# A change to a kernel

A Trainium2 kernel in raw Bass. Each change is traced through the code before it is run; then its result is given, and at the end why.

## The inputs

From the reference program:

~~~python
kernel_name = 'mk_gnn_resnorm_d4_gnn_r32_14f152'
~~~

The reference program's inputs, by name, type and shape:

~~~text
x: float32 [3125, 96]
src: int32 [103125]
dst: int32 [103125]
edge_attr_96: float32 [103125, 96]
L0_gnn_W_self: float32 [96, 96]
L0_gnn_W_neigh: float32 [96, 96]
L0_gnn_b: float32 [96]
L1_gnn_Wq: float32 [96, 96]
L1_gnn_bq: float32 [96]
L1_gnn_Wk: float32 [96, 96]
L1_gnn_bk: float32 [96]
L1_gnn_We: float32 [96, 96]
L1_gnn_be: float32 [96]
L1_gnn_Wv: float32 [96, 96]
L1_gnn_bv: float32 [96]
L2_gnn_weight: float32 [96, 96]
L2_gnn_bias: float32 [96]
L3_gnn_W_lin: float32 [96, 96]
L3_gnn_b_lin: float32 [96]
L3_gnn_W_root: float32 [96, 96]
L3_gnn_b_root: float32 [96]
~~~

## The kernel

This version passes the check below. Parts that the changes do not touch are left out, as marked.

~~~python
# ... lines 1 to 8 stand in the diff
    H = 8
    HD = D // H
    NB = x_in.shape[0] // P
    NR = NB * P
    NT = src_in.shape[1]
    G = 5
    CG = 6
    CT = G * CG
    C = NT // CT
    HT = CT // 2
    KV_RING = 3
    USED0 = KV_RING + 1
# ... lines 21 to 27 stand in the diff
            return ctx.enter_context(nc.sbuf_tensor(name, shape, dt))
        def pb(name, shape, dt=fp32):
            return ctx.enter_context(nc.psum_tensor(name, shape, dt))
        def sem(name):
            return ctx.enter_context(nc.semaphore(name))
        kv_tab = nc.dram_tensor("kv_tab", [NR, 2 * D], fp32, kind="Internal").ap()
        q_tab = nc.dram_tensor("q_tab", [NR, 3 * D], bf16, kind="Internal").ap()
        t2_tab = nc.dram_tensor("t2_tab", [NR, D], fp32, kind="Internal").ap()
        t3_tab = nc.dram_tensor("t3_tab", [NR, D], fp32, kind="Internal").ap()
        WA = D + 1
        WT = D + H
        sums = {0: nc.dram_tensor("sum0", [NR, WA], fp32, kind="Internal").ap(),
                1: nc.dram_tensor("sum1", [NR, WT], fp32, kind="Internal").ap(),
                2: nc.dram_tensor("sum2", [NR, WA], fp32, kind="Internal").ap(),
                3: nc.dram_tensor("sum3", [NR, WA], fp32, kind="Internal").ap()}
        tables = {0: x_in, 2: t2_tab, 3: t3_tab}
        def rows(ap):
            return ap.rearrange("(b p) d -> p b d", p=P)
        ident = sb("ident", [P, P])
# ... lines 47 to 57 stand in the diff
        base0 = sb("base0", [P, C])
# ... lines 59 to 61 left out
        span_m = sb("span_m", [1, 1])
# ... lines 63 to 69 stand in the diff
        outdeg = sb("outdeg", [P, NB])
# ... lines 71 to 80 stand in the diff
        w_edge_t = sb("w_edge_t", [D + 1, D])
        w_gcn_t = sb("w_gcn_t", [D + 1, D])
        w_lr_t = sb("w_lr_t", [D + 1, 2 * D])
# ... lines 84 to 106 stand in the diff
        Q_ps = [bank[2], bank[3]]
        T_ps = [bank[4][:, :].bitcast(bf16), bank[5][:, :].bitcast(bf16)]
        acc = bank[6]
        N_t = [bank[0], bank[1]]
        N_o = [bank[2], bank[3]]
        s_in_x, s_in_e, s_in_w, s_zeroed = sem("in_x"), sem("in_e"), sem("in_w"), sem("zeroed")
        s_zeros = sem("zeros_ready")
        s_pool = sem("pool_step")
        s_ident = sem("ident_ready")
        s_identb = sem("identb_ready")
        s_prep = sem("prep_step")
# ... lines 118 to 123 stand in the diff
                n = f"L{k}_"
                self.idx_ready = [sem(n + f"idx_ready{i}") for i in range(2)]
                self.gathered = [sem(n + f"gathered{i}") for i in range(KV_RING)]
                self.used = sem(n + "used")
                self.oh_ready = sem(n + "onehot")
# ... lines 129 to 134 left out
        L = {k: Agg(k) for k in range(4)}
# ... lines 136 to 143 left out
        s_sqrt_in, s_sqrt = sem("sqrt_input"), sem("sqrt_done")
        s_kvq, s_t2, s_t3, s_final = sem("kvq_ready"), sem("t2_ready"), sem("t3_ready"), sem("final_ready")
        s_stored = sem("stored")
        s_waited = sem("waited")
        sums_whole = [sem(f"sums{k}_whole") for k in range(4)]
# ... lines 149 to 156 stand in the diff
        @block.sync
        def _(sp):
            sp.dma_start(dst_all[:, :], dst_in).then_inc(s_in_e, 16)
            sp.dma_start(src_all[:, :], src_in).then_inc(s_in_e, 16)
            sp.dma_start(xa[:, :, :], rows(x_in)).then_inc(s_in_x, 16)
            for t, w in ((w_self_t, w_self), (w_neigh_t, w_neigh), (w_kvq_t, w_kvq), (w_edge_t, w_edge),
                         (w_gcn_t, w_gcn), (w_lr_t, w_lin_root)):
                sp.dma_start(t[:, :], w).then_inc(s_in_w, 16)
# ... lines 165 to 171 stand in the diff
                sp.dma_start(idx[:, h, :], src_in[:, bass.ds(c * CT + h * HT, HT)]).then_inc(a.idx_ready[h], 16)
            def aggregate(k):
                a = L[k]
                with sp.Fori(0, npass) as p:
                    with sp.Fori(0, C) as c:
                        it = sp.snap(p * C + c)
                        for h in range(2):
# ... lines 179 to 184 stand in the diff
                        it = sp.snap(p * C + c)
# ... lines 186 to 189 left out
                        for g in range(CG):
# ... lines 191 to 193 left out
                            sp.dma_start(ea[0:D, g % KV_RING, :],
                                         ea_in[:, bass.ds(c * (CT * P) + g * (G * P), G * P)]
                                         ).then_inc(a.ea_ready[g % KV_RING], 16)
# ... lines 197 to 243 stand in the diff
                        it = pool.snap(p * C + c)
                        for g in range(CG):
                            h = g // (CG // 2)
                            if g % (CG // 2) == 0:
                                pool.wait_ge(a.idx_ready[h], (it + 1) * 16)
                            wait_alone(pool, a.used, it * CG + g + 2)
# ... lines 250 to 256 stand in the diff
                                b = pool.value_load(base_i[0:1, bass.ds(c, 1)], min_val=0, max_val=LAST_BASE)
                                add_window(a, k, w_sum, b, p * (C + 1) + c)
                    b = pool.value_load(base_i[0:1, C:C + 1], min_val=0, max_val=LAST_BASE)
                    add_window(a, k, w_sum, b, p * (C + 1) + C)
# ... lines 261 to 272 stand in the diff
                with act.Fori(0, NB // 2) as i:
                    for u in range(2):
                        n = i * 2 + (u + m * NB)
                        act.wait_ge(n_tr, n + 1)
                        for k, src in enumerate(ins):
                            last = nc.scalar.copy(xs[:, u, k * D:(k + 1) * D],
                                                  src[:, bass.ds(i * 2 + u, 1), 0:D].rearrange("p o d -> p (o d)"))
                        last.then_inc(n_staged, 1)
                    for u in range(2):
                        n = i * 2 + (u + m * NB)
                        act.wait_ge(n_tr, n + 3)
                        act.wait_ge(n_mm, n + 1)
                        w = len(ins) * P
                        nc.scalar.copy(xT[0:D, u, 0:w], N_t[u][0:D, 0:w]).then_inc(n_xT, 1)
            roots = [0]
            def root(ap):
# ... lines 289 to 296 stand in the diff
            with act.Fori(0, npass) as p:
                with act.Fori(0, C) as c:
# ... lines 299 to 302 left out
                    for g in range(CG):
# ... lines 304 to 308 left out
                        nc.scalar.copy(oh[:, u, :, :].rearrange("p g n -> p (g n)"),
                                       oh_b[:, u, :, :].rearrange("p g n -> p (g n)")).then_inc(a.oh32, 1)
                        act.wait_ge(a.sc, n + 1)
                        nc.scalar.activation(msg[:, u, :, D:WT], sc[:, u, :].rearrange("p (g h) -> p g h", h=H),
# ... lines 313 to 321 stand in the diff
            pe.wait_ge(s_ident, 1)
            pe.wait_ge(s_prep, 4)
            for m in range(2):
                last = nc.tensor.transpose(bank[m][0:C, 0:P], cmin[:, m * C:(m + 1) * C], ident[:, :])
            last.then_inc(s_prep_pe, 1)
            pe.wait_ge(s_prep, 8)
# ... lines 328 to 343 stand in the diff
                with pe.Fori(0, npass) as p:
                    with pe.Fori(0, C) as c:
                        it = pe.snap(p * C + c)
                        pe.wait_ge(a.flush_ready, p * (C + 1) + c + 1)
                        for g in range(CG):
                            r = g % KV_RING
# ... lines 350 to 356 stand in the diff
                pe.wait_ge(n_go, m + 1)
                with pe.Fori(0, NB // 2) as i:
                    for u in range(2):
                        n = i * 2 + (u + m * NB)
                        pe.wait_ge(n_staged, n + 1)
                        pe.wait_ge(n_xT, n + 1)
                        for k in range(len(widths)):
                            last = nc.tensor.transpose(N_t[u][0:D, k * P:(k + 1) * P], xs[:, u, k * D:(k + 1) * D],
                                                       ident[:, :])
                        last.then_inc(n_tr, 1)
                    for u in range(2):
                        n = i * 2 + (u + m * NB)
                        pe.wait_ge(n_xT, n + 3)
                        pe.wait_ge(n_ev, n + 1)
                        for k, (w, w_rows) in enumerate(widths):
# ... lines 372 to 378 stand in the diff
            a = A
            def segment(it, g):
# ... lines 381 to 383 left out
                for j in range(G):
                    last = nc.tensor.matmul(acc[:, 0:WT], oh[:, g % 2, j, :], msg[:, g % 2, j, :],
                                            start=(g == 0 and j == 0), stop=(g == CG - 1 and j == G - 1))
                last.then_inc(a.seg, 1)
            with pe.Fori(0, npass) as p:
                with pe.Fori(0, C) as c:
                    it = pe.snap(p * C + c)
                    for g in range(CG):
                        u, r, n = g % 2, g % KV_RING, it * CG + g
# ... lines 393 to 399 stand in the diff
                        pe.wait_ge(a.ohT_sb, n + 1)
                        for j in range(G):
                            last = nc.tensor.transpose(T_ps[u][:, j * P:(j + 1) * P], oh_b[:, u, j, :], ident_b[:, :])
                        last.then_inc(a.ohT_ps, 1)
# ... lines 404 to 410 left out
                        for j in range(G):
                            for part in range(3):
                                last = nc.tensor.matmul(Q_ps[u][:, j * D:(j + 1) * D], ohT[:, u, j, :],
                                                        q_win[:, part * D:(part + 1) * D],
# ... lines 415 to 424 stand in the diff
                def __init__(self, s, base=0):
                    self.s, self.n, self.base = s, 0, base
                def __call__(self, ins):
                    self.n += 1
# ... lines 429 to 441 stand in the diff
            dve.wait_ge(s_in_e, 32)
            prep(V.tensor_copy(dst_f[:, :], dst_all[:, :]))
# ... lines 444 to 456 left out
            prep(V.tensor_tensor(slot0[:, :].rearrange("p (c t) -> p c t", t=CT),
                                 dst_f[:, :].rearrange("p (c t) -> p c t", t=CT),
# ... lines 459 to 489 stand in the diff
                st = Steps(a.step)
                st(V.tensor_copy(slot[:, :], slot0[:, :]))
                st(V.tensor_copy(base_f[:, :], base0[0:1, :]))
# ... lines 493 to 506 stand in the diff
                dve.wait_ge(a.flushed, (p * (C + 1) + c + 1) * 16)
# ... lines 508 to 514 stand in the diff
                        it = dve.snap(p * C + c)
                        for g in range(CG):
                            dve.wait_ge(a.used, it * CG + g + KV_RING)
                            onehot(oh[:, g % 2, :, :], P, slot, c * CT + g * G).then_inc(a.oh_ready, 1)
                        dve.wait_ge(a.used, (it + 1) * CG + USED0)
                        copy_window(a, p, c, it, WA)
                    close_pass(k, p)
            roots = [0]
            def root(ins):
                roots[0] += 1
                ins.then_inc(s_sqrt_in, 1)
                dve.wait_ge(s_sqrt, roots[0])
# ... lines 527 to 536 left out
            def node(m, n_out, evict):
                with dve.Fori(0, NB // 2) as i:
                    for u in range(2):
                        dve.wait_ge(n_mm, i * 2 + (u + m * NB + 3))
                        evict(i * 2 + u, N_o[u]).then_inc(n_ev, 1)
                dve.wait_ge(n_ev, (m + 1) * NB + 2)
# ... lines 543 to 556 stand in the diff
            V.sem_inc(n_go, 1)
# ... lines 558 to 571 stand in the diff
                dve.wait_ge(a.gathered[r], (it * 2 + g // KV_RING + 1) * (16 * G))
                pr = prod[:, u, :].rearrange("p (g d) -> p g d", g=G)
                V.tensor_tensor(pr, kv[:, r, :, 0:D], E_ps[u][:, 0:G * D].rearrange("p (g d) -> p g d", g=G),
                                ALU.mult).then_inc(a.t1, 1)
# ... lines 576 to 585 left out
            def messages(it, g):
# ... lines 587 to 589 left out
                V.tensor_tensor(msg[:, u, :, 0:D].rearrange("p g (h d) -> p g h d", h=H),
                                kv[:, r, :, D:2 * D].rearrange("p g (h d) -> p g h d", h=H), w,
                                ALU.mult).then_inc(a.used, 1)
            def slots(it, c, g):
                n = it * CG + g
# ... lines 595 to 604 stand in the diff
                        if g:
# ... lines 606 to 610 left out
                    dve.wait_ge(a.seg, (it + 1) * CG + 2)
# ... lines 612 to 618 stand in the diff
            for h in range(H):
                st(V.tensor_tensor(agg[:, :, h * HD:(h + 1) * HD], agg[:, :, h * HD:(h + 1) * HD],
                                   agg[:, :, D + h:D + h + 1].broadcast_to([P, NB, HD]), ALU.mult))
            st(V.tensor_tensor(ya[:, :, :], agg[:, :, 0:D], xa[:, :, :], ALU.add))
# ... lines 623 to 639 stand in the diff
            st(V.tensor_tensor(ya[:, :, :], ya[:, :, :], xa[:, :, :], ALU.add))
            layer_norm(ya[:, :, :], xa[:, :, :])
            V.sem_inc(s_final, 1)
def kernel(x, src, dst, edge_attr_96, L0_gnn_W_self, L0_gnn_W_neigh, L0_gnn_b, L1_gnn_Wq, L1_gnn_bq, L1_gnn_Wk, L1_gnn_bk,
# ... lines 644 to 649 left out
    P, NR, NT, E, N = 128, 26 * 128, 810, 103125, 3125
# ... lines 651 to 675 left out
# ... lines 676 to 681 stand in the diff
~~~

## The check

Each version is built for the chip and then run in the instruction-level simulator with its race detector on. The run must end, and the outputs must be finite and agree with the reference within bounds. A version can fail by a data race, a semaphore race, a deadlock, NaN or inf, wrong values, a read of memory that it has not written, or a refusal by the build. The simulator fills memory that was never written with NaN and refuses most reads of bytes that still belong to an earlier tile.

## Change 1, to the kernel above

~~~diff
--- before.py
+++ after.py
@@ -1,8 +1,9 @@
 import concourse.bass as bass
 from concourse import mybir
 from contextlib import ExitStack
-def residual_gnn_kernel(nc, x_in, src_in, dst_in, ea_in, w_self, w_neigh, w_kvq, w_edge, w_gcn, w_lin_root, out):
+def residual_gnn_kernel(nc, x_in, src_in, dst_in, ea_in, w_self, w_neigh, w_kvq, w_edge, w_gcn, w_lin_root, out, n_nodes, n_edges):
     fp32, bf16, i32 = mybir.dt.float32, mybir.dt.bfloat16, mybir.dt.int32
+    fp16, u8 = mybir.dt.float16, mybir.dt.uint8
     ALU, ACT, AX = mybir.AluOpType, mybir.ActivationFunctionType, mybir.AxisListType.X
     P = 128
     D = 96
@@ -21,7 +22,13 @@
     QSCALE = float(HD) ** -0.5
     PAD_DST = 1 << 20
     LAST_BASE = NR - P
-    PASSES_MAX = (3125 - 1) // P + 1
+    PASSES_MAX = (n_nodes - 1) // P + 1
+    NH = (n_nodes + P - 1) // P
+    SW = 16
+    BT = 3
+    BC = NT // BT
+    KEYS = NH * SW
+    ACT_H = 15
     ctx = ExitStack()
     with ctx:
         def sb(name, shape, dt=fp32):
@@ -47,11 +54,22 @@
         ident_b = sb("ident_b", [P, P], bf16)
         iota_i = sb("iota_i", [P, P], i32)
         iota_f = sb("iota_f", [P, P])
+        key_i = sb("key_i", [P, KEYS], i32)
+        iota_h = sb("iota_h", [P, KEYS], fp16)
+        ones = sb("ones", [P, P])
+        zero_b = sb("zero_b", [P, P], bf16)
+        first_f = sb("first_f", [1, BC])
+        first_i = sb("first_i", [1, BC], i32)
+        degsum = sb("degsum", [P, 1])
+        bad_f = sb("bad_f", [1, 1])
+        bad_i = sb("bad_i", [1, 1], i32)
+        outpart = sb("outpart", [P, NH])
         src_all = sb("src_all", [P, NT], i32)
         dst_all = sb("dst_all", [P, NT], i32)
         dst_f = sb("dst_f", [P, NT])
         slot0 = sb("slot0", [P, NT])
         slot = sb("slot", [P, NT])
+        key = slot
         cmin = sb("cmin", [P, 2 * C])
         cred = sb("cred", [C, 2])
         cwide = sb("cwide", [C, 2, P])
@@ -63,7 +81,6 @@
         span_i = sb("span_i", [1, 1], i32)
         xa = sb("xa", [P, NB, D])
         ya = sb("ya", [P, NB, D])
-        za = sb("za", [P, NB, D])
         agg = sb("agg", [P, NB, WT])
         sq = agg[:, :, 0:D]
         stat = sb("stat", [P, 4, NB])
@@ -71,10 +88,23 @@
         indeg = sb("indeg", [P, NB])
         dinv_out = sb("dinv_out", [P, NB])
         dinv_in = sb("dinv_in", [P, NB])
-        kvq = sb("kvq", [P, NB, 3 * D])
-        qs = sb("qs", [P, NB, 3 * D], bf16)
-        r3 = kvq[:, :, D:2 * D]
-        t3 = kvq[:, :, 0:D]
+        parts = sb("parts", [P, NB, 3 * D + 2], bf16)
+        MID, LOW, HIGH, ONE = 0, D, 2 * D, 3 * D
+        counts = sb("counts", [P, NH, NH * P], u8)
+        area = sb("area", [P, NB * 3 * D])
+        kvq = area[:, :].rearrange("p (b d) -> p b d", d=3 * D)
+        at = 0
+        def carve(n):
+            nonlocal at
+            at += n
+            return area[:, at - n:at]
+        kv = carve(KV_RING * G * 2 * D).rearrange("p (r g d) -> p r g d", r=KV_RING, g=G)
+        oh = carve(2 * G * P).rearrange("p (u g n) -> p u g n", u=2, g=G)
+        ea = carve(KV_RING * G * P).rearrange("p (r n) -> p r n", r=KV_RING)
+        prod = carve(2 * G * D).rearrange("p (u n) -> p u n", u=2)
+        r3 = area[:, (KV_RING * 2 * D + 2 * P) * G:][:, 0:NB * D].rearrange("p (b d) -> p b d", d=D)
+        block_b = area[:, 0:NH * P].bitcast(bf16).rearrange("p (u h n) -> p u h n", u=2, h=NH)
+        key_oh = area[:, 0:BT * KEYS].bitcast(bf16).rearrange("p (u t n) -> p u t n", u=2, t=BT)
         w_self_t = sb("w_self_t", [D + 1, D])
         w_neigh_t = sb("w_neigh_t", [D, D])
         w_kvq_t = sb("w_kvq_t", [D + 1, 3 * D])
@@ -84,23 +114,14 @@
         xs = sb("xs", [P, 2, 2 * D])
         xT = sb("xT", [D + 1, 2, 2 * P])
         idx = sb("idx", [P, 2, HT], i32)
-        kv = sb("kv", [P, KV_RING, G, 2 * D])
-        xg = sb("xg", [P, KV_RING, G, WA])
-        ea = sb("ea", [D + 1, KV_RING, G * P])
-        oh = sb("oh", [P, 2, G, P])
         oh_b = sb("oh_b", [P, 2, G, P], bf16)
         ohT = sb("ohT", [P, 2, G, P], bf16)
         q_land = sb("q_land", [P, 3 * D], bf16)
         q_win = sb("q_win", [P, 3 * D], bf16)
-        prod = sb("prod", [P, 2, G * D])
         sc = sb("sc", [P, 2, G * H])
         msg = sb("msg", [P, 2, G, WT])
         flush = sb("flush", [P, WT])
-        zeros = sb("zeros", [P, NB * WT])
-        lo_i = sb("lo_i", [P, NT], i32)
-        hi_i = sb("hi_i", [P, NT], i32)
         lo_f = sb("lo_f", [P, NT])
-        hi_f = sb("hi_f", [P, NT])
         oh_hi = sb("oh_hi", [P, 2, G, NB], bf16)
         bank = [pb(f"bank{i}", [P, 512]) for i in range(8)]
         E_ps = [bank[0], bank[1]]
@@ -118,6 +139,15 @@
         s_prep_pe = sem("prep_transposed")
         s_base = sem("bases_ready")
         s_deg_oh, s_deg_mm = sem("deg_onehot"), sem("deg_summed")
+        b_clear, b_oh, b_mm, b_fix, b_wr = (sem("counts_clear"), sem("window_onehot"), sem("window_summed"),
+                                            sem("window_joined"), sem("window_written"))
+        d_go, d_cv, d_ca, d_mm, d_ea, d_st, d_ev = (sem("dense_parts"), sem("dense_block_dve"), sem("dense_block_act"),
+                                              sem("dense_product"), sem("dense_high_part"), sem("dense_mid_part"), sem("dense_evicted"))
+        s_degsum, s_total, s_bad = sem("degree_sums"), sem("total"), sem("bad_known")
+        s_outdeg = sem("outdeg_step")
+        d_parts = sem("dense_dve_step")
+        deg_step = sem("outdeg_dve_step")
+        s_tab2, s_tab3 = sem("t2_stored"), sem("t3_stored")
         block = ctx.enter_context(nc.Block())
         class Agg:
             def __init__(self, k):
@@ -149,8 +179,11 @@
         sums_loaded = [sem(f"sums{k}_loaded") for k in range(4)]
         def passes(eng):
             eng.wait_ge(s_base, 1)
-            span = eng.value_load(span_i[0:1, 0:1], min_val=0, max_val=3124)
+            span = eng.value_load(span_i[0:1, 0:1], min_val=0, max_val=n_nodes - 1)
             return eng.snap(span // P + 1, min_val=1, max_val=PASSES_MAX)
+        def load_bad(eng):
+            eng.wait_ge(s_bad, 1)
+            return eng.value_load(bad_i[0:1, 0:1], min_val=0, max_val=1)
         def wait_alone(eng, s, value):
             eng.wait_ge(s, value)
             eng.sem_inc(s_waited, 1)
@@ -165,7 +198,8 @@
             sp.wait_ge(s_zeros, 1)
             for k in range(4):
                 w = sums[k].shape[1]
-                sp.dma_start(sums[k].rearrange("(p b) d -> p (b d)", p=P), zeros[:, 0:NB * w]).then_inc(s_zeroed, 16)
+                sp.dma_start(sums[k].rearrange("(p b) d -> p (b d)", p=P),
+                             agg[:, :, :].rearrange("p b d -> p (b d)")[:, 0:NB * w]).then_inc(s_zeroed, 16)
             npass = passes(sp)
             def load_idx(a, it, c, h):
                 sp.wait_ge(a.used, it * CG + h * (CG // 2) + 1)
@@ -179,6 +213,7 @@
                             load_idx(a, it, c, h)
             def attention():
                 a = A
+                sp.wait_ge(a.go, 2)
                 with sp.Fori(0, npass) as p:
                     wait_alone(sp, a.pass_ready, p + 1)
                     with sp.Fori(0, C) as c:
@@ -197,47 +232,52 @@
             def load_sums(k, w):
                 sp.wait_ge(sums_whole[k], 1)
                 sp.dma_start(agg[:, :, 0:w], rows(sums[k])).then_inc(sums_loaded[k], 16)
-            aggregate(0)
-            load_sums(0, WA)
+            bad = load_bad(sp)
+            with sp.If(bad):
+                aggregate(0)
+                load_sums(0, WA)
             sp.wait_ge(s_kvq, 1)
             sp.dma_start(rows(kv_tab), kvq[:, :, 0:2 * D]).then_inc(s_stored, 16)
-            sp.dma_start(rows(q_tab), qs[:, :, :]).then_inc(s_stored, 16)
+            sp.dma_start(rows(q_tab), parts[:, :, 0:3 * D]).then_inc(s_stored, 16)
             sp.wait_ge(s_stored, 32)
             sp.sem_inc(L[1].go, 1)
             attention()
             load_sums(1, WT)
-            sp.wait_ge(s_t2, 1)
-            sp.dma_start(rows(t2_tab), ya[:, :, :]).then_inc(s_stored, 16)
-            sp.wait_ge(s_stored, 48)
-            sp.sem_inc(L[2].go, 1)
-            aggregate(2)
-            load_sums(2, WA)
-            sp.wait_ge(s_t3, 1)
-            sp.dma_start(rows(t3_tab), t3).then_inc(s_stored, 16)
+            with sp.If(bad):
+                sp.wait_ge(s_t2, 1)
+                sp.dma_start(rows(t2_tab), ya[:, :, :]).then_inc(s_tab2, 16)
+                sp.wait_ge(s_tab2, 16)
+                sp.sem_inc(L[2].go, 1)
+                aggregate(2)
+                load_sums(2, WA)
+            with sp.If(bad):
+                sp.wait_ge(s_t3, 1)
+                sp.dma_start(rows(t3_tab), ya[:, :, :]).then_inc(s_tab3, 16)
+                sp.wait_ge(s_tab3, 16)
+                sp.sem_inc(L[3].go, 1)
+                aggregate(3)
+                load_sums(3, WA)
+            sp.wait_ge(s_final, 1)
+            full = n_nodes // P
+            sp.dma_start(out[0:full * P, :].rearrange("(b p) d -> p b d", p=P), xa[:, 0:full, :]).then_inc(s_stored, 16)
+            sp.dma_start(out[full * P:n_nodes, :], xa[0:n_nodes - full * P, full, :]).then_inc(s_stored, 16)
             sp.wait_ge(s_stored, 64)
-            sp.sem_inc(L[3].go, 1)
-            aggregate(3)
-            load_sums(3, WA)
-            sp.wait_ge(s_final, 1)
-            full = 3125 // P
-            sp.dma_start(out[0:full * P, :].rearrange("(b p) d -> p b d", p=P), xa[:, 0:full, :]).then_inc(s_stored, 16)
-            sp.dma_start(out[full * P:3125, :], xa[0:3125 - full * P, full, :]).then_inc(s_stored, 16)
-            sp.wait_ge(s_stored, 96)
         @block.gpsimd
         def _(pool):
             nc.gpsimd.memset(ident[:, :], 0.0).then_inc(s_pool, 1)
             nc.gpsimd.iota(iota_i[:, :], [[1, P]], base=0, channel_multiplier=0).then_inc(s_pool, 1)
-            pool.wait_ge(s_pool, 2)
+            nc.gpsimd.iota(key_i[:, :], [[1, KEYS]], base=0, channel_multiplier=0).then_inc(s_pool, 1)
+            pool.wait_ge(s_pool, 1)
             nc.gpsimd.affine_select(out=ident[:, :], in_=ident[:, :], compare_op=ALU.not_equal, fill=1.0, base=0,
                                     pattern=[[-1, P]], channel_multiplier=1).then_inc(s_ident, 1)
+            nc.gpsimd.memset(counts[:, :, :].rearrange("p h n -> p (h n)").bitcast(i32), 0).then_inc(b_clear, 1)
             npass = passes(pool)
             def add_window(a, k, w, b, n):
                 pool.wait_ge(a.flush_ready, n + 1)
                 pool.dma_start(sums[k][bass.ds(b, P), :], flush[:, 0:w], accum_op=ALU.add).then_inc(a.flushed, 16)
-            def run(k, table, ring, w_row, w_sum):
+            def run(k, table, w_row, w_sum):
                 a = L[k]
-                if k:
-                    pool.wait_ge(a.go, 1)
+                pool.wait_ge(a.go, 2 if k else 1)
                 with pool.Fori(0, npass) as p:
                     wait_alone(pool, a.pass_ready, p + 1)
                     with pool.Fori(0, C) as c:
@@ -250,7 +290,7 @@
                             for j in range(G):
                                 col = (g % (CG // 2)) * G + j
                                 pool.indirect_dma_start(
-                                    ring[:, g % KV_RING, j, 0:w_row], None, table,
+                                    kv[:, g % KV_RING, j, 0:w_row], None, table,
                                     bass.IndirectOffsetOnAxis(ap=idx[:, h, col:col + 1], axis=0)
                                     ).then_inc(a.gathered[g % KV_RING], 16)
                             if g == 2:
@@ -261,12 +301,40 @@
                 pool.wait_ge(a.flushed, npass * (16 * (C + 1)))
                 nc.gpsimd.sem_inc(sums_whole[k], 1)
             pool.wait_ge(s_zeroed, 64)
-            run(0, x_in, xg, D, WA)
-            run(1, kv_tab, kv, 2 * D, WT)
-            run(2, t2_tab, xg, D, WA)
-            run(3, t3_tab, xg, D, WA)
+            bad = load_bad(pool)
+            with pool.If(bad):
+                run(0, x_in, D, WA)
+            run(1, kv_tab, 2 * D, WT)
+            with pool.If(bad):
+                run(2, t2_tab, D, WA)
+            with pool.If(bad):
+                run(3, t3_tab, D, WA)
         @block.scalar
         def _(act):
+            act.wait_ge(b_clear, 1)
+            act.wait_ge(b_oh, 1)
+            with act.Fori(0, BC // 2) as i:
+                for u in range(2):
+                    c = i * 2 + u
+                    first = act.value_load(first_i[0:1, bass.ds(c, 1)], min_val=0, max_val=n_nodes)
+                    act.wait_ge(b_fix, c + 1)
+                    nc.scalar.copy(counts[:, :, bass.ds(first, SW)],
+                                   bank[u][:, 0:KEYS].rearrange("p (h n) -> p h n", n=SW)).then_inc(b_wr, 1)
+            def dense(m):
+                def convert(b, u):
+                    act.wait_ge(d_mm, b + (m * NH + 1))
+                    nc.scalar.copy(block_b[:, u, 0:ACT_H, :], counts[:, 0:ACT_H, bass.ds(b * P, P)]).then_inc(d_ca, 1)
+                def evict(b, u):
+                    act.wait_ge(d_mm, b + (m * NH + 3))
+                    nc.scalar.copy(agg[:, bass.ds(b, 1), 0:WA].rearrange("p o d -> p (o d)"),
+                                   N_o[u][:, HIGH:HIGH + WA]).then_inc(d_ea, 1)
+                act.wait_ge(d_go, m + 1)
+                convert(0, 0)
+                with act.Fori(0, NH // 2) as i:
+                    for u in range(2):
+                        convert(i * 2 + (u + 1), 1 - u)
+                        evict(i * 2 + u, u)
+                evict(NH - 1, 0)
             npass = passes(act)
             def node(m, ins):
                 act.wait_ge(n_go, m + 1)
@@ -289,8 +357,10 @@
                 roots[0] += 1
                 act.wait_ge(s_sqrt_in, roots[0])
                 nc.scalar.activation(ap, ap, ACT.Sqrt).then_inc(s_sqrt, 1)
+            dense(0)
+            bad = load_bad(act)
             root(dinv_in[:, :])
-            node(0, [xa, za])
+            node(0, [xa, agg])
             root(stat[:, 2, :])
             node(1, [xa])
             a = A
@@ -313,9 +383,17 @@
                                              ACT.Exp).then_inc(a.exp, 1)
             root(dinv_out[:, :])
             root(stat[:, 2, :])
-            node(2, [za])
+            with act.If(bad):
+                act.nop()
+            with act.Else():
+                dense(1)
+            node(2, [agg])
             root(stat[:, 2, :])
             node(3, [xa])
+            with act.If(bad):
+                act.nop()
+            with act.Else():
+                dense(2)
             root(stat[:, 2, :])
         @block.tensor
         def _(pe):
@@ -328,16 +406,42 @@
             for m in range(2):
                 last = nc.tensor.transpose(bank[2 + m][:, 0:C], cwide[:, m, :], ident[0:C, 0:C])
             last.then_inc(s_prep_pe, 1)
-            zb = zeros[:, :].bitcast(bf16)
-            pe.wait_ge(s_deg_oh, 1)
-            nc.tensor.matmul(bank[7][:, 0:NB], zb[:, 0:P], zb[:, 0:NB], start=True, stop=False, skip_group_check=True)
-            with pe.Fori(0, NT // (2 * G)) as i:
+            pe.wait_ge(s_prep, 15)
+            nc.tensor.matmul(bank[4][:, 0:BC], ones[0:1, :], first_f[0:1, :], start=True, stop=True).then_inc(s_prep_pe, 1)
+            with pe.Fori(0, BC // 2) as i:
                 for u in range(2):
-                    pe.wait_ge(s_deg_oh, i * 2 + u + 2)
-                    for j in range(G):
-                        last = nc.tensor.matmul(bank[7][:, 0:NB], oh_b[:, u, j, :], oh_hi[:, u, j, :],
-                                                start=False, stop=False, skip_group_check=True)
-                    last.then_inc(s_deg_mm, 1)
+                    c = i * 2 + u
+                    pe.wait_ge(b_oh, c + 1)
+                    pe.wait_ge(b_wr, c + 1)
+                    for t in range(BT):
+                        last = nc.tensor.matmul(bank[u][:, 0:KEYS], oh_b[:, u, t, :], key_oh[:, u, t, :],
+                                                start=(t == 0), stop=(t == BT - 1))
+                    last.then_inc(b_mm, 1)
+            def dense(m):
+                def product(b, u):
+                    n = b + m * NH
+                    pe.wait_ge(d_ca, n + 1)
+                    pe.wait_ge(d_cv, n + 1)
+                    pe.wait_ge(d_ev, n + 1)
+                    for h in range(NH):
+                        last = nc.tensor.matmul(N_o[u][:, 0:ONE + 1], block_b[:, u, h, :], parts[:, h, 0:ONE + 1],
+                                                start=(h == 0), stop=(h == NH - 1))
+                    last.then_inc(d_mm, 1)
+                with pe.Fori(0, NH // 2) as i:
+                    for u in range(2):
+                        product(i * 2 + u, u)
+                product(NH - 1, 0)
+            def out_degrees():
+                pe.wait_ge(s_deg_oh, 1)
+                nc.tensor.matmul(bank[7][:, 0:NB], zero_b[:, :], zero_b[:, 0:NB], start=True, stop=False,
+                                 skip_group_check=True)
+                with pe.Fori(0, NT // (2 * G)) as i:
+                    for u in range(2):
+                        pe.wait_ge(s_deg_oh, i * 2 + u + 2)
+                        for j in range(G):
+                            last = nc.tensor.matmul(bank[7][:, 0:NB], oh_b[:, u, j, :], oh_hi[:, u, j, :],
+                                                    start=False, stop=False, skip_group_check=True)
+                        last.then_inc(s_deg_mm, 1)
             npass = passes(pe)
             def aggregate(k):
                 a = L[k]
@@ -350,7 +454,7 @@
                             pe.wait_ge(a.gathered[r], (it * 2 + g // KV_RING + 1) * (16 * G))
                             pe.wait_ge(a.oh_ready, it * CG + g + 1)
                             for j in range(G):
-                                last = nc.tensor.matmul(acc[:, 0:WA], oh[:, g % 2, j, :], xg[:, r, j, :],
+                                last = nc.tensor.matmul(acc[:, 0:WA], oh[:, g % 2, j, :], kv[:, r, j, 0:WA],
                                                         start=(g == 0 and j == 0), stop=(g == CG - 1 and j == G - 1))
                             last.then_inc(a.used, 1)
             def node(m, widths, n_out):
@@ -372,7 +476,12 @@
                             last = nc.tensor.matmul(N_o[u][:, 0:n_out], xT[0:w_rows, u, k * P:(k + 1) * P], w[:, :],
                                                     start=(k == 0), stop=(k == len(widths) - 1))
                         last.then_inc(n_mm, 1)
-            aggregate(0)
+            dense(0)
+            pe.wait_ge(s_degsum, 1)
+            nc.tensor.matmul(bank[4][0:1, 0:1], degsum[:, :], ones[:, 0:1], start=True, stop=True).then_inc(s_total, 1)
+            bad = load_bad(pe)
+            with pe.If(bad):
+                aggregate(0)
             pe.wait_ge(s_in_w, 96)
             node(0, [(w_self_t, D + 1), (w_neigh_t, D)], D)
             node(1, [(w_kvq_t, D + 1)], 3 * D)
@@ -393,7 +502,7 @@
                         pe.wait_ge(a.ea_ready[r], (it * 2 + g // KV_RING + 1) * 16)
                         pe.wait_ge(a.t1, n + 1)
                         for j in range(G):
-                            last = nc.tensor.matmul(E_ps[u][:, j * D:(j + 1) * D], ea[:, r, j * P:(j + 1) * P],
+                            last = nc.tensor.matmul(E_ps[u][:, j * D:(j + 1) * D], ea[0:D + 1, r, j * P:(j + 1) * P],
                                                     w_edge_t[:, :], start=True, stop=True)
                         last.then_inc(a.e_done, 1)
                         pe.wait_ge(a.oh_ready, n + 1)
@@ -415,10 +524,18 @@
                                                         start=(part == 0), stop=(part == 2))
                         last.then_inc(a.q_done, 1)
                     segment(it, CG - 1)
-            aggregate(2)
+            with pe.If(bad):
+                out_degrees()
+            with pe.If(bad):
+                aggregate(2)
+            with pe.Else():
+                dense(1)
             node(2, [(w_gcn_t, D + 1)], D)
             node(3, [(w_lr_t, D + 1)], 2 * D)
-            aggregate(3)
+            with pe.If(bad):
+                aggregate(3)
+            with pe.Else():
+                dense(2)
         @block.vector
         def _(dve):
             class Steps:
@@ -429,13 +546,15 @@
                     ins.then_inc(self.s, 1)
                     dve.wait_ge(self.s, self.base + self.n)
             V = nc.vector
-            V.memset(zeros[:, :], 0.0).then_inc(s_zeros, 1)
+            V.memset(agg[:, :, :], 0.0).then_inc(s_zeros, 1)
             for s_ in (n_tr, n_xT, n_mm, n_ev):
                 V.sem_inc(s_, 2)
             for k in range(4):
                 V.sem_inc(L[k].used, USED0)
             V.sem_inc(A.e_done, KV_RING)
             V.sem_inc(A.qwin, 1)
+            for s_ in (b_wr, d_mm, d_ev):
+                V.sem_inc(s_, 2)
             for s_ in (A.oh32, A.ohT_ps, A.ohT_sb, A.q_done, A.t1, A.t2, A.seg):
                 V.sem_inc(s_, 2)
             prep = Steps(s_prep)
@@ -459,31 +578,97 @@
                                  base0[:, :].unsqueeze(2).broadcast_to([P, C, CT]), ALU.subtract))
             prep(V.memset(base_i[:, :], 0))
             V.tensor_copy(span_i[:, :], span_m[:, :]).then_inc(s_base, 1)
+            prep(V.memset(ones[:, :], 1.0))
+            prep(V.tensor_scalar(first_f[:, :], dst_f[0:1, :].rearrange("p (c t) -> p c t", t=BT)[:, :, 0], float(n_nodes),
+                                 None, ALU.min))
             dve.wait_ge(s_ident, 1)
             prep(V.tensor_copy(ident_b[:, :], ident[:, :]))
             prep(V.tensor_copy(iota_f[:, :], iota_i[:, :]))
-            for t in (xT,):
-                prep(V.memset(t[D:D + 1, :, :], 1.0))
-            prep(V.memset(ea[D:D + 1, :, :], 1.0))
-            prep(V.memset(xg[:, :, :, D:WA], 1.0))
-            prep(V.tensor_scalar(lo_i[:, :], src_all[:, :], P - 1, None, ALU.bitwise_and))
-            prep(V.tensor_scalar(hi_i[:, :], src_all[:, :], 7, None, ALU.logical_shift_right))
-            prep(V.tensor_copy(lo_f[:, :], lo_i[:, :]))
-            prep(V.tensor_copy(hi_f[:, :], hi_i[:, :]))
-            prep(V.tensor_scalar(dst_f[:, :], dst_f[:, :], float(PAD_DST), float(PAD_DST), ALU.is_ge, ALU.mult))
-            prep(V.tensor_tensor(hi_f[:, :], hi_f[:, :], dst_f[:, :], ALU.add))
-            V.sem_inc(s_deg_oh, 1)
-            V.sem_inc(s_deg_mm, 2)
+            prep(V.tensor_copy(iota_h[:, :], key_i[:, :]))
+            prep(V.memset(zero_b[:, :], 0.0))
+            prep(V.memset(xT[D:D + 1, :, :], 1.0))
+            prep(V.tensor_scalar(dst_all[:, :], src_all[:, :], P - 1, None, ALU.bitwise_and))
+            prep(V.tensor_scalar(src_all[:, :], src_all[:, :], 7, None, ALU.logical_shift_right))
+            prep(V.tensor_copy(lo_f[:, :], dst_all[:, :]))
+            dve.wait_ge(s_prep_pe, 3)
+            prep(V.tensor_copy(first_i[:, :], first_f[:, :]))
+            prep(V.tensor_tensor(key[:, :].rearrange("p (c t) -> p c t", t=BT),
+                                 dst_f[:, :].rearrange("p (c t) -> p c t", t=BT),
+                                 bank[4][:, 0:BC].unsqueeze(2).broadcast_to([P, BC, BT]), ALU.subtract))
+            prep(V.tensor_scalar(dst_f[:, :], key[:, :], float(SW), float(PAD_DST), ALU.is_ge, ALU.mult))
+            prep(V.tensor_tensor(dst_f[:, :], dst_f[:, :], key[:, :], ALU.add))
+            prep(V.tensor_scalar(key[:, :], key[:, :], 0.0, float(PAD_DST), ALU.is_lt, ALU.mult))
+            prep(V.tensor_tensor(dst_f[:, :], dst_f[:, :], key[:, :], ALU.add))
+            prep(V.scalar_tensor_tensor(out=key[:, :], in0=src_all[:, :], scalar=float(SW), in1=dst_f[:, :],
+                                        op0=ALU.mult, op1=ALU.add))
             def onehot(dst, width, vals, at):
                 return V.tensor_tensor(dst, iota_f[:, 0:width].unsqueeze(1).broadcast_to([P, G, width]),
                                        vals[:, bass.ds(at, G)].unsqueeze(2).broadcast_to([P, G, width]), ALU.is_equal)
-            with dve.Fori(0, NT // (2 * G)) as i:
+            def window_onehots(c, u):
+                for t in range(BT):
+                    V.tensor_scalar(oh_b[:, u, t, :], iota_h[:, 0:P], lo_f[:, bass.ds(c * BT + t, 1)], None, ALU.is_equal)
+                    last = V.tensor_scalar(key_oh[:, u, t, :], iota_h[:, :], key[:, bass.ds(c * BT + t, 1)], None,
+                                           ALU.is_equal)
+                last.then_inc(b_oh, 1)
+            def join(c, u):
+                first = dve.value_load(first_i[0:1, bass.ds(c, 1)], min_val=0, max_val=n_nodes)
+                dve.wait_ge(b_mm, c + 1)
+                dve.wait_ge(b_wr, c + 2)
+                shared = bank[u][:, 0:KEYS].rearrange("p (h n) -> p h n", n=SW)[:, :, 0]
+                V.tensor_tensor(shared, shared, counts[:, :, bass.ds(first, 1)].rearrange("p h o -> p (h o)"),
+                                ALU.add).then_inc(b_fix, 1)
+            dve.wait_ge(b_clear, 1)
+            window_onehots(0, 0)
+            with dve.Fori(0, BC // 2 - 1) as i:
                 for u in range(2):
-                    dve.wait_ge(s_deg_mm, i * 2 + u + 1)
-                    onehot(oh_b[:, u, :, :], P, lo_f, (i * 2 + u) * G)
-                    onehot(oh_hi[:, u, :, :], NB, hi_f, (i * 2 + u) * G).then_inc(s_deg_oh, 1)
-            dve.wait_ge(s_deg_mm, NT // G + 2)
-            prep(V.tensor_scalar(outdeg[:, :], bank[7][:, 0:NB], 1.0, None, ALU.max))
+                    window_onehots(i * 2 + (u + 1), 1 - u)
+                    join(i * 2 + u, u)
+            window_onehots(BC - 1, 1)
+            join(BC - 2, 0)
+            join(BC - 1, 1)
+            dve.wait_ge(b_wr, BC + 2)
+            def split(src, rest, st):
+                st(V.tensor_copy(parts[:, :, HIGH:HIGH + D], src))
+                st(V.tensor_tensor(rest, src, parts[:, :, HIGH:HIGH + D], ALU.subtract))
+                st(V.tensor_copy(parts[:, :, MID:MID + D], rest))
+                st(V.tensor_tensor(rest, rest, parts[:, :, MID:MID + D], ALU.subtract))
+                st(V.tensor_copy(parts[:, :, LOW:LOW + D], rest))
+            def dense(m, src, st):
+                split(src, agg[:, :, 0:D], st)
+                st(V.memset(agg[:, NH:NB, :], 0.0))
+                st(V.memset(parts[:, :, ONE:ONE + 1], 1.0))
+                V.sem_inc(d_go, 1)
+                def convert(b, u):
+                    dve.wait_ge(d_mm, b + (m * NH + 1))
+                    V.tensor_copy(block_b[:, u, ACT_H:NH, :], counts[:, ACT_H:NH, bass.ds(b * P, P)]).then_inc(d_cv, 1)
+                def evict(b, u):
+                    n = b + m * NH
+                    row = agg[:, bass.ds(b, 1), 0:D].rearrange("p o d -> p (o d)")
+                    dve.wait_ge(d_mm, n + 3)
+                    dve.wait_ge(d_ea, n + 1)
+                    V.tensor_tensor(row, row, N_o[u][:, MID:MID + D], ALU.add).then_inc(d_st, 1)
+                    dve.wait_ge(d_st, n + 1)
+                    V.tensor_tensor(row, row, N_o[u][:, LOW:LOW + D], ALU.add).then_inc(d_ev, 1)
+                convert(0, 0)
+                with dve.Fori(0, NH // 2) as i:
+                    for u in range(2):
+                        convert(i * 2 + (u + 1), 1 - u)
+                        evict(i * 2 + u, u)
+                evict(NH - 1, 0)
+                dve.wait_ge(d_ev, (m + 1) * NH + 2)
+            def out_degrees():
+                st = Steps(deg_step)
+                st(V.tensor_scalar(slot[:, :], slot0[:, :], float(n_nodes), float(PAD_DST), ALU.is_ge, ALU.mult))
+                st(V.tensor_tensor(slot[:, :], slot[:, :], src_all[:, :], ALU.add))
+                V.sem_inc(s_deg_oh, 1)
+                V.sem_inc(s_deg_mm, 2)
+                with dve.Fori(0, NT // (2 * G)) as i:
+                    for u in range(2):
+                        dve.wait_ge(s_deg_mm, i * 2 + u + 1)
+                        onehot(oh_b[:, u, :, :], P, lo_f, (i * 2 + u) * G)
+                        onehot(oh_hi[:, u, :, :], NB, slot, (i * 2 + u) * G).then_inc(s_deg_oh, 1)
+                dve.wait_ge(s_deg_mm, NT // G + 2)
+                st(V.tensor_scalar(outdeg[:, :], bank[7][:, 0:NB], 1.0, None, ALU.max))
             npass = passes(dve)
             def start_pass_state(k):
                 a = L[k]
@@ -493,14 +678,14 @@
                 return st
             def open_pass(k, p):
                 a = L[k]
-                st = Steps(a.step, p * 4 + 2)
+                st = Steps(a.step, p * 4 + 3)
                 st(V.tensor_scalar(base_i[0:1, 1:C + 1], base_f[:, :], float(LAST_BASE), None, ALU.min))
                 st(V.memset(flush[:, :], 0.0))
                 V.sem_inc(a.pass_ready, 1)
                 V.sem_inc(a.flush_ready, 1)
             def close_pass(k, p):
                 dve.wait_ge(L[k].flushed, (p + 1) * (16 * (C + 1)))
-                st = Steps(L[k].step, p * 4 + 4)
+                st = Steps(L[k].step, p * 4 + 5)
                 st(V.tensor_scalar(slot[:, :], slot[:, :], float(-P), None, ALU.add))
                 st(V.tensor_scalar(base_f[:, :], base_f[:, :], float(P), None, ALU.add))
             def copy_window(a, p, c, n, w):
@@ -508,7 +693,9 @@
                 V.tensor_copy(flush[:, 0:w], acc[:, 0:w]).then_inc(a.flush_ready, 1)
             def aggregate(k):
                 a = L[k]
-                start_pass_state(k)
+                pass_state = start_pass_state(k)
+                pass_state(V.memset(kv[:, :, :, D:WA], 1.0))
+                V.sem_inc(a.go, 1)
                 with dve.Fori(0, npass) as p:
                     open_pass(k, p)
                     with dve.Fori(0, C) as c:
@@ -543,14 +730,29 @@
             st = Steps(n_step)
             def blk(t, b, w=D):
                 return t[:, bass.ds(b, 1), 0:w].rearrange("p o d -> p (o d)")
-            aggregate(0)
-            dve.wait_ge(sums_loaded[0], 16)
+            def dense_or_edges(k, m):
+                with dve.If(bad):
+                    aggregate(k)
+                    dve.wait_ge(sums_loaded[k], 16)
+                with dve.Else():
+                    dense(m, ya[:, :, :], Steps(d_parts, 7 * (m - 1)))
+            dve.wait_ge(s_in_x, 16)
+            dve.wait_ge(s_zeroed, 64)
+            dense(0, xa[:, :, :], st)
+            V.reduce_sum(degsum[:, :], agg[:, :, D:WA].rearrange("p b o -> p (b o)"), AX).then_inc(s_degsum, 1)
+            dve.wait_ge(s_total, 1)
+            st(V.tensor_scalar(bad_f[:, :], bank[4][0:1, 0:1], float(n_edges), None, ALU.not_equal))
+            V.tensor_copy(bad_i[:, :], bad_f[:, :]).then_inc(s_bad, 1)
+            bad = load_bad(dve)
+            with dve.If(bad):
+                aggregate(0)
+                dve.wait_ge(sums_loaded[0], 16)
             st(V.tensor_scalar(indeg[:, :], agg[:, :, D:WA].rearrange("p b o -> p (b o)"), 1.0, None, ALU.max))
             root(V.tensor_copy(dinv_in[:, :], indeg[:, :]))
             st(V.reciprocal(dinv_in[:, :], dinv_in[:, :]))
             st(V.reciprocal(stat[:, 0, :], indeg[:, :]))
             dve.wait_ge(s_in_x, 16)
-            V.tensor_tensor(za[:, :, :], agg[:, :, 0:D], stat[:, 0, :].unsqueeze(2).broadcast_to([P, NB, D]),
+            V.tensor_tensor(agg[:, :, 0:D], agg[:, :, 0:D], stat[:, 0, :].unsqueeze(2).broadcast_to([P, NB, D]),
                             ALU.mult).then_inc(n_go, 1)
             node(0, D, lambda b, ps: V.tensor_tensor(blk(ya, b), blk(xa, b), ps[:, 0:D], ALU.add))
             layer_norm(ya[:, :, :], xa[:, :, :])
@@ -558,14 +760,13 @@
             node(1, 3 * D, lambda b, ps: V.tensor_copy(blk(kvq, b, 3 * D), ps[:, 0:3 * D]))
             q = kvq[:, :, 2 * D:3 * D]
             st(V.tensor_scalar(q, q, QSCALE, None, ALU.mult))
-            for part in range(3):
-                piece = qs[:, :, part * D:(part + 1) * D]
-                st(V.tensor_copy(piece, q))
-                if part < 2:
-                    st(V.tensor_tensor(q, q, piece, ALU.subtract))
+            split(q, q, st)
             V.sem_inc(s_kvq, 1)
             a = A
-            start_pass_state(1)
+            pass_state = start_pass_state(1)
+            dve.wait_ge(s_stored, 32)
+            pass_state(V.memset(ea[D:D + 1, :, :], 1.0))
+            V.sem_inc(a.go, 1)
             def scores(it, g):
                 u, r, n = g % 2, g % KV_RING, it * CG + g
                 dve.wait_ge(a.e_done, n + KV_RING + 1)
@@ -595,10 +796,15 @@
                 dve.wait_ge(a.ohT_ps, n + 1)
                 dve.wait_ge(a.oh32, n + 1)
                 onehot(oh_b[:, g % 2, :, :], P, slot, c * CT + g * G).then_inc(a.oh_ready, 1)
+            SLICE = (n_nodes + C - 1) // C
             with dve.Fori(0, npass) as p:
                 open_pass(1, p)
+                V.memset(outdeg[:, :], 0.0).then_inc(s_outdeg, 1)
                 with dve.Fori(0, C) as c:
                     it = dve.snap(p * C + c)
+                    V.tensor_reduce(outpart[:, :], counts[:, :, bass.ds(c * SLICE, SLICE)], AX, ALU.add).then_inc(s_outdeg, 1)
+                    dve.wait_ge(s_outdeg, p * (2 * C + 1) + c * 2 + 2)
+                    V.tensor_tensor(outdeg[:, 0:NH], outdeg[:, 0:NH], outpart[:, :], ALU.add).then_inc(s_outdeg, 1)
                     slots(it, c, 0)
                     for g in range(CG):
                         scores(it, g)
@@ -612,7 +818,9 @@
                     copy_window(a, p, c, it, WT)
                 close_pass(1, p)
             dve.wait_ge(sums_loaded[1], 16)
-            root(V.tensor_copy(dinv_out[:, :], outdeg[:, :]))
+            with dve.If(bad):
+                out_degrees()
+            root(V.tensor_scalar(dinv_out[:, :], outdeg[:, :], 1.0, None, ALU.max))
             st(V.reciprocal(dinv_out[:, :], dinv_out[:, :]))
             st(V.tensor_scalar(agg[:, :, D:WT], agg[:, :, D:WT], 1e-6, None, ALU.add))
             st(V.reciprocal(agg[:, :, D:WT], agg[:, :, D:WT]))
@@ -623,17 +831,21 @@
             layer_norm(ya[:, :, :], xa[:, :, :])
             V.tensor_tensor(ya[:, :, :], xa[:, :, :], dinv_out[:, :].unsqueeze(2).broadcast_to([P, NB, D]),
                             ALU.mult).then_inc(s_t2, 1)
-            aggregate(2)
-            dve.wait_ge(sums_loaded[2], 16)
-            V.tensor_tensor(za[:, :, :], agg[:, :, 0:D], dinv_in[:, :].unsqueeze(2).broadcast_to([P, NB, D]),
+            dve.wait_ge(s_t2, 1)
+            dense_or_edges(2, 1)
+            V.tensor_tensor(agg[:, :, 0:D], agg[:, :, 0:D], dinv_in[:, :].unsqueeze(2).broadcast_to([P, NB, D]),
                             ALU.mult).then_inc(n_go, 1)
             node(2, D, lambda b, ps: V.tensor_tensor(blk(ya, b), blk(xa, b), ps[:, 0:D], ALU.add))
             layer_norm(ya[:, :, :], xa[:, :, :])
             V.sem_inc(n_go, 1)
-            node(3, 2 * D, lambda b, ps: V.tensor_copy(blk(kvq, b, 2 * D), ps[:, 0:2 * D]))
-            V.tensor_tensor(t3, t3, dinv_in[:, :].unsqueeze(2).broadcast_to([P, NB, D]), ALU.mult).then_inc(s_t3, 1)
-            aggregate(3)
-            dve.wait_ge(sums_loaded[3], 16)
+            def evict3(b, ps):
+                V.tensor_copy(blk(r3, b), ps[:, D:2 * D])
+                return V.tensor_copy(blk(ya, b), ps[:, 0:D])
+            node(3, 2 * D, evict3)
+            V.tensor_tensor(ya[:, :, :], ya[:, :, :], dinv_in[:, :].unsqueeze(2).broadcast_to([P, NB, D]),
+                            ALU.mult).then_inc(s_t3, 1)
+            dve.wait_ge(s_t3, 1)
+            dense_or_edges(3, 2)
             st(V.tensor_tensor(ya[:, :, :], agg[:, :, 0:D], dinv_in[:, :].unsqueeze(2).broadcast_to([P, NB, D]), ALU.mult))
             st(V.tensor_tensor(ya[:, :, :], ya[:, :, :], r3, ALU.add))
             st(V.tensor_scalar(ya[:, :, :], ya[:, :, :], 0.0, None, ALU.max))
@@ -676,6 +888,6 @@
     nc = bacc.Bacc("TRN2", target_bir_lowering=False, num_devices=1)
     args = [nc.dram_tensor(n, list(a.shape), mb.dt.from_np(a.dtype), kind="ExternalInput").ap() for n, a in arrays.items()]
     out = nc.dram_tensor("out", [N, 96], mb.dt.float32, kind="ExternalOutput").ap()
-    residual_gnn_kernel(nc, *args, out)
+    residual_gnn_kernel(nc, *args, out, N, E)
     r = run_bass_kernel_spmd(nc, [arrays], core_ids=[0])
     return r.results[0]["out"]
~~~

### Trace

1. Hunks in order:
 - Signature and constants: NB=26, NH=25, SW=16, BT=3, BC=270, KEYS=400, ACT_H=15.
 - New buffers key_i, iota_h, ones, first_f, first_i, degsum, bad_i, outpart; `key = slot`; za removed.
 - parts, counts and area, with kv, oh, ea, prod, r3, block_b, key_oh and kvq carved from area; qs, xg and zeros removed.
 - New semaphores b_*, d_*, s_outdeg, s_tab2, s_tab3 and others.
 - SP: zeroing from agg, If(bad) around the edge layers, final wait 64.
 - Pool: s_pool wait 2 becomes 1, counts memset, go thresholds.
 - ACT: window writes to counts, dense copies.
 - PE: window matmuls into bank 0/1, dense into bank 2/3, total into bank 4.
 - DVE: keys, one-hots, join, split, dense, out-degree sums, step bases, agg in place of za, evict3.

2. Space. counts is 80000 B, area 29952, parts 15080, xa and ya 19968, agg 10816, six NT rows 19440. With the rest the sum is near 204000 B against about 212992 B usable, some 9 KB under.

3. Carving. kv takes columns 0..2880, oh to 4160, ea to 6080, prod to 7040 of 7488. r3 is 4160..6656. block_b uses 3200 columns (6400 bf16 = 2*25*128), and key_oh uses 1200. So r3 overlaps ea and prod but not kv, oh or block_b, and survives both forms of the last layer.

4. Pool start. Does `pool.wait_ge(s_pool, 1)` leave iota_i and key_i unordered for DVE, which waits only on s_ident? The select increments s_ident. The Trainium skill's GPSIMD page says that an instruction completes only when all eight cores are done, and a core takes the next instruction after its share of the last. Completion of the select therefore covers both iotas. The memset is the first increment, so the select's own input is ready.

5. First values. PE waits `s_prep, 15` for ones and first_f. The preparation lines between are partly left out, so the exact count is unverifiable. Visible at the tail are slot0, base_i, ones and first_f, which need 11 steps before them; 8 precede the second transposes, leaving three for the base and span work, which is plausible. Eight more DVE steps precede `dve.wait_ge(s_prep_pe, 3)`, so even a slightly short count would not hang.

6. Keys. A pad has dst_f = 1048576. Window 269 gets first = min(PAD, 3125) = 3125, and its keys stay far above 399. Negative keys get PAD added. The largest valid key is 24*16+15 = 399, exact in fp16 iota_h. `bass.ds(first, SW)` ends at 3141, under 3200.

7. Window loop, with b_wr starting at 2.
 - PE c=0 waits b_oh 1 and b_wr 1. Join 0 waits b_mm 1 and b_wr 2. ACT waits b_fix 1 and raises b_wr to 3. Join 1 waits b_wr 3, so it reads counts after write 0. PE c=2 waits b_wr 3, so bank 0 has been read by ACT.
 - One-hots for c+1 follow join c-1, which waited b_mm c; the slot is free.
 - The last loop trip joins 267; then one-hots 269, joins 268 and 269, and the wait for 272 = 270+2.
 - Can PE, DVE and ACT meet in one bank? Each hands over by b_mm, b_fix and b_wr, so no.
 - ACT reads first_i after `act.wait_ge(b_oh, 1)`, which follows the prep step that wrote it. The pool memset of counts is closed by b_clear on both engines.

8. Values of counts. Sorted edges make the new window start at or after every earlier destination, so only column 0 needs the old count, and join adds it. A span over 16 loses edges, and the total then differs from n_edges, giving bad=1. About 384 edges cover some 12 nodes, so bad=0 is expected.

9. Dense, d_mm and d_ev starting at 2. Convert n waits d_mm n+1, meaning products through n-2. Product n waits d_ev n+1, meaning evictions through n-2. Evict n waits d_mm n+3, product n done. DVE also waits d_ea n+1, so ACT and DVE do not read one bank at once. The loop converts up to b=24 and evicts up to 23, then `evict(NH - 1, 0)`.
 NH is odd: does n=25 reuse bank 2 and block slot 0 too early? For m=1, product 25 waits d_ev 26, which leaves eviction 24 open. But ACT's convert waits d_go 2, sent after DVE waited d_ev 27, and product waits d_ca 26. Closed.

10. Columns. MID 0, LOW 96, HIGH 192, ONE 288; the product writes 289 columns, and ACT moves 192..288 into agg 0..96. Row block 25 is set to zero. Node h*128+p matches src>>7 and src&127.

11. agg. DVE waits `s_zeroed, 64` before splitting into it, so the zeroing DMAs have read it. As input of node(0) and node(2), agg is staged by ACT before layer_norm reuses it through sq, since node ends on n_ev.

12. Steps. Aggregation now takes three start steps, matching `p * 4 + 3`; two in open and two in close give four a pass. dense has 5+2 steps, matching `7 * (m - 1)`.

13. Attention. kvq shares bytes with kv, oh, ea and prod. DVE waits `s_stored, 32` before the ones row; pool and SP wait go 2, one increment from SP and one from DVE. ACT's oh copies come behind oh_ready. q_tab receives the three pieces in another order, harmless for a sum.

14. Out-degrees. SLICE is 3151//27 = 116, and 27*116 = 3132 covers 3125 within 3200. Memset gives s_outdeg 1, reduce 2, wait 2; c=26 waits 54; p=1 waits 57 after memset 56 and reduce 57. All agree.

15. evict3's first copy has no increment, but the second, on the same DVE queue, carries it. The Trainium skill calls that queue strict FIFO, and node waits n_ev before r3 is read.

16. s_stored totals 32+32 = 64, matching the last wait. SP, Pool, ACT, PE and DVE wait s_bad before branching and take the same side. Nothing feeding s_bad lies behind it: x load, zeroing and dense(0) come earlier.

17. Weighing. No fault follows from the printed lines. The riskiest access is the reuse of area by kv, ea and block_b, closed by `dve.wait_ge(s_stored, 32)`, the go threshold of 2 and d_go. The remaining doubt is the unseen prep count of 15. The forecast is a pass.

Verdict before the run: it passes the check (chance of passing: 80 in 100).

### Result

The version passed the check.

## Why change 1 passed

A near version failed with a data race:

~~~text
RaceCondition: Single-core race (core 0)
READ(first_i) without proper synchronization with prior op WRITE(first_i) which is DVE instruction #26, but this READ is only synchronized with DVE instructions through #0.
Prior Instruction I-2863 : DVE TensorCopy wait:S[prep_transposed]>=3 out=[dt.int32@first_i_set:[[270, 1], [1, 270]]] in=[dt.float32@first_f_set:[[270, 1], [1, 270]]]  update:S[prep_step]++1
Current Instruction I-1196 : ACT TensorLoad out=[R[Activation_tmp_load_first_i_1189]] in=[dt.int32@first_i_set:R[Activation_tmp_1194][[270, 1], [1, 1]], dt.int32@first_i_set:R[Activation_tpb_base_hi][[270, 1], [1, 1]]] 
~~~

From that version to this one:

~~~diff
--- before.py
+++ after.py
@@ -313,4 +313,5 @@
         def _(act):
             act.wait_ge(b_clear, 1)
+            act.wait_ge(b_oh, 1)
             with act.Fori(0, BC // 2) as i:
                 for u in range(2):
~~~

The place most easily broken is the first `act.value_load(first_i[0:1, bass.ds(c, 1)], ...)`. It stands before `act.wait_ge(b_fix, c + 1)`, so that wait cannot cover it. `act.wait_ge(b_clear, 1)` orders ACT only behind Pool's work up to the memset of `counts`.

The line that closes it is `act.wait_ge(b_oh, 1)`. DVE writes `first_i` through `prep(...)`, which waits for the write's own increment. It calls `window_onehots(0, 0)`, whose last instruction increments `b_oh`, only later. `first_i` is written once, so one wait covers all 270 loads.

The near version lacks exactly that line. Its message names the pair: DVE TensorCopy I-2863 writes `first_i`, ACT TensorLoad I-1196 reads it, and the read is "only synchronized with DVE instructions through #0". The value is the column at which ACT writes into `counts`; what a stale one does on a chip was not run.

The deciding rule is in the architecture page of the Trainium skill: engines run in parallel and synchronize only through semaphores. The message applies it to this pair.

The other new hand-overs hold in the printed lines: `b_mm`, `b_fix` and `b_wr` pass banks 0 and 1 along, `d_go` covers the odd `NH` between dense calls, and `go` at 2 with `dve.wait_ge(s_stored, 32)` guards the reuse of `area`.

The trace in hindsight. The forecast was right. Step 7 decided it: "ACT reads first_i after `act.wait_ge(b_oh, 1)`, which follows the prep step that wrote it", the very pair in the near version's message. Step 17 ranked the reuse of `area` as riskiest instead; that is a ranking and its closing lines are real.

Recounted: 2+270 = 272 for `b_wr`, 27*116 = 3132, 25+2 = 27 for `d_ev`, 32+32 = 64 for `s_stored`.

Step 5 rests on left-out prep lines for the count of 15, and step 8 guesses sorted edges and bad=0. Step 2's total was not itemised. The pass settles that the space fits and that the count of 15 does no harm in the simulator; it does not show which side of `If(bad)` ran.

To carry over. To carry over, as a rule: when an engine gains a register load of a table that another engine computes, find a wait standing before the load that the writer's engine meets only after the table is complete; a later wait in the same loop body does not cover the first load, and one on a third engine's memset does not cover it unless that engine had waited for the writer before it.
